# RWKV time mixing, layer norm, top-two mixture of experts, layer norm

A Trainium2 kernel in raw Bass, and a series of changes to it. Each change is traced through the code, then its result is given.

The kernel walks 32 slots, four 128-channel chunks for each of eight batches, and then a tail that finishes the last batches. The Tensor engine forms keys, values, receptances, projections and the expert products in eight named PSUM banks; Vector runs the scans, residual additions and gating; Scalar evaluates exponentials, logarithms and copies; GpSimd forms low parts, denominators and normalised tiles. A token tile is numbered 0 to 31, and `PARTS` groups tiles into nine feed-forward parts, the last batch giving parts `LAST` and `LAST + 1` of two tiles each. All buffers are allocated by hand, and each engine's program is ordered against the others only by counting semaphores, where a wait for a count stands for a particular tile, chunk or part.

## The inputs

The reference program's inputs, by name, type and shape:

~~~text
L0_attn_hidden: float32 [8, 512, 512]
L0_attn_time_decay: float32 [512]
L0_attn_time_first: float32 [512]
L0_attn_time_mix_key: float32 [1, 1, 512]
L0_attn_time_mix_value: float32 [1, 1, 512]
L0_attn_time_mix_receptance: float32 [1, 1, 512]
L0_attn_Wk: float32 [512, 512]
L0_attn_Wv: float32 [512, 512]
L0_attn_Wr: float32 [512, 512]
L0_attn_Wo: float32 [512, 512]
L0_ffn_router_w: float32 [8, 512]
L0_ffn_down_w: float32 [8, 16, 512]
L0_ffn_up_w: float32 [8, 512, 16]
~~~

## The kernel

This version passes the check below. Parts that the changes do not touch are left out, as marked.

~~~python
import math
from contextlib import ExitStack
import concourse.bass as bass
from concourse import mybir
F32 = mybir.dt.float32
F32R = mybir.dt.float32r
ALU = mybir.AluOpType
ACT = mybir.ActivationFunctionType
AX = mybir.AxisListType
NB, T, H = 8, 512, 512
C = H // 128
NT = T // 128
E, I = 8, 16
EI = E * I
HD = EI + E
U = NB * C
LAST = NB - 1
NEG = -1e38
EPS = 1e-5
NKT = 2 * C
NRW = 7
CLIP = 22.0
E_CLIP = math.exp(-CLIP)
TABLES = "natural_log_exp_and_others"
def rwkv_moe_postln(nc, x, xt, vec, wk, wv, wr, wo, dr, up, tri, out):
    with ExitStack() as ctx:
        def sb(name, shape, dt=F32):
            return ctx.enter_context(nc.sbuf_tensor(name, shape, dt))
        def bank(name):
            return ctx.enter_context(nc.psum_tensor(name, [128, 512], F32))
        def sem(name):
            return ctx.enter_context(nc.semaphore(name))
        WKH, WKL = sb("WKH", [128, C, H], F32R), sb("WKL", [128, C, H], F32R)
        WVH, WVL = sb("WVH", [128, C, H], F32R), sb("WVL", [128, C, H], F32R)
        WRH, WRL = sb("WRH", [128, C, H], F32R), sb("WRL", [128, C, H], F32R)
        WOH, WOL = sb("WOH", [128, C, H], F32R), sb("WOL", [128, C, H], F32R)
        DR = sb("DR", [128, C, HD])
        IDN = sb("IDN", [128, 128])
        TRI = sb("TRI", [128, E * E])
        VEC = sb("VEC", [128, 5, C])
        CST = sb("CST", [128, 7, C])
        sb("GAP0", [128, 48])
        XT = sb("XT", [128, C, T + 1])
        XN = [sb(f"XN{i}", [128, NT, H]) for i in range(2)]
        D = sb("D", [128, C, T])
        KT = sb("KT", [128, NKT, T])
        KH, KL = sb("KH", [128, C, T], F32R), sb("KL", [128, C, T], F32R)
        VH, VL = sb("VH", [128, C, T], F32R), sb("VL", [128, C, T], F32R)
        RH, RL = sb("RH", [128, C, T], F32R), sb("RL", [128, C, T], F32R)
        M = sb("M", [128, T + 1])
        sb("GAP1", [128, 8])
        EX = sb("EX", [128, 2, T])
        NUM, DEN = sb("NUM", [128, T + 1]), sb("DEN", [128, T + 1])
        NU, DQ = sb("NU", [128, T]), sb("DQ", [128, T])
        JUNK = sb("JUNK", [128, T])
        RW = sb("RW", [128, NRW, T])
        TH, TL = sb("TH", [128, C, 128], F32R), sb("TL", [128, C, 128], F32R)
        HS = [sb(f"HS{i}", [128, NT, HD]) for i in range(2)]
        GS = sb("GS", [128, 3, NT * E])
        GM = sb("GM", [128, 3, NT])
        SUM1, SQ1, LV1, RS1, NM1 = (sb(n + "1", [128, 3 * NT]) for n in ("SUM", "SQ", "LV", "RS", "NM"))
        ST, MV = sb("ST", [128, 7, 6]), sb("MV", [128, 7, 2])
        SQ2, LV2, RS2 = (sb(n + "2", [128, 3 * NT]) for n in ("SQ", "LV", "RS"))
        SUMU, NMU, ZERO = sb("SUMU", [128, 1]), sb("NMU", [128, 1]), sb("ZERO", [128, 1])
        sb("GAP2", [128, 8])
        with ExitStack() as shared:
            X1T, _, AGT, UP = (shared.enter_context(nc.sbuf_tensor(n, d, F32)) for n, d in
                               (("X1T", [128, C, T]), ("GAP3", [128, 16]), ("AGT", [128, T]), ("UP", [128, H])))
        AGL, AGH, _ = sb("AGL", [128, T], F32R), sb("AGH", [128, T], F32R), sb("X1U", [128, 2, T])
        sb("GAP4", [128, 16])
        UPH, UPL = sb("UPH", [128, H], F32R), sb("UPL", [128, H], F32R)
        PK = [bank("PK0"), bank("PK1")]
        PV, PR = bank("PV"), bank("PR")
        PP, PH, PT, PU = bank("PP"), bank("PH"), bank("PT"), bank("PU")
        UPT = KT[:, 1, :]
        TD, NTD, CC, QB = (CST[:, i, :] for i in range(4))
        KEPT = CST[:, 4:7, :]
        def full(b, which, c):
# ... lines 79 to 84 left out
            return KT[:, (C * (2 * (b - 1) + which) + c) % NKT, :]
        def xn_at(t):
            b, n = divmod(t, NT)
            return XT[:, n, 1:T + 1] if b == LAST else XN[b % 2][:, n, :]
        def col(t):
            b, n = divmod(t, NT)
            i = NT * (2 if b == LAST else b % 2) + n
            return slice(i, i + 1)
        STEPS = [(b, 0, NT) for b in range(LAST)] + [(LAST, 0, NT // 2), (LAST, NT // 2, NT)]
        spare = EX[:, :, :].rearrange("p a t -> p (a t)")
        def step_of(t):
            b, n = divmod(t, NT)
            return b + (b == LAST and n >= NT // 2)
# ... lines 98 to 114 left out
            def tiled(self, a):
                return a.rearrange("p (n h) -> p n h", n=self.n)
        PARTS = [Part(k) for k in range(len(STEPS))]
        def tail_bank(t, *banks):
            return banks[t % NT][:, :]
        def projected_at(t):
            if t // NT == LAST:
                return tail_bank(t, PP, PT, PK[0], PH)
            return (PU if t // NT == LAST - 1 and t % 2 else PP)[:, :]
        def turned_at(t):
            return tail_bank(t, PK[1], PV, PK[1], PV) if t // NT == LAST else PT[:, :]
# ... lines 126 to 130 left out
                return AGT[:, :].rearrange("p (c t) -> p c t", c=C)
            return X1T[:, 2 + t % 2, :].rearrange("p (c t) -> p c t", c=C)
        def hidden_at(t):
            return ((PR, PP)[t % 2] if t // NT == LAST else PH)[:, 0:HD]
        def up_at(t):
            if t // NT == LAST:
                return tail_bank(t, PT, PK[0], PK[1], PV)
            if t // NT == LAST - 1:
                return tail_bank(t, PV, PR, PP, PU)
            return tail_bank(t, PU, PH, PK[0], PU) if t // NT == LAST - 2 else PU[:, :]
        MEASURED = [NT * (LAST - 2) + 1, NT * LAST + 2, NT * LAST + 3]
        MEASURED1 = [NT * LAST + 1, NT * LAST + 3]
        FINISHED = [NT * LAST + 2, NT * LAST + 3]
        def normalised(t):
            return t + 1 - sum(m <= t for m in FINISHED)
        def squared(t, measured):
            return t + 1 - sum(m <= t for m in measured)
        def hs_at(t):
            p = PARTS[step_of(t)]
            return p.hs[:, t - p.tiles[0], :]
        FIRST, SPLIT = NT, NT * LAST
        ODD = 3 * C
        def by_pool(n):
            return n - (n >= ODD)
        def rw_at(u):
            b, c = divmod(u, C)
            return 2 * (C - 1) - c if b % 2 else c
        def half_at(b, c):
            return C - 1 - c if b % 2 else c
        def first_mix(which, c):
            return c + 1 + C * which if which == 2 else c + 1 + 2 * which + 2 * (c >= 2)
        def halved(t):
            return min(t, SPLIT) - FIRST
        def sems(names):
            return {n: sem("s_" + n) for n in names.split()}
# ... lines 166 to 171 left out
        SLOTS = range(U)
# ... lines 173 to 178 left out
        def batch(b):
            return 0 <= b < NB
        def gated(s):
            if s == U - 1:
                return LAST - 1
            return s // C - 2 if s % C == 1 and batch(s // C - 2) else None
        @block.sync
        def _(eng):
            def load_xt(b, c):
                if b:
                    eng.wait_ge(q["kt"], 3 * C * (b - 1) + 2 * C + c + 1)
                eng.dma_start(XT[:, c, 1:T + 1], xt[b, 128 * c:128 * c + 128, :]).then_inc(q[f"xt{c}"], 16)
            def load_xn(b, n):
                if b == LAST:
                    eng.wait_ge(q["kt"], 3 * C * NB)
                    eng.dma_start(XT[:, n, 1:T + 1], x[b, 128 * n:128 * n + 128, :]).then_inc(q[f"xt{n}"], 16)
                    return
# ... lines 196 to 199 left out
            def store(b, n):
                if NT * b + n == FINISHED[0]:
                    eng.wait_ge(q["fin"], 1)
                else:
                    eng.wait_ge(q["nrm2"], normalised(NT * b + n))
                eng.dma_start(out[b, 128 * n:128 * n + 128, :], xn_at(NT * b + n)).then_inc(q[f"out{n}"], 16)
            def load_w(dst, src, s, lo=0, hi=H):
                eng.dma_start(dst[:, :, lo:hi], src.rearrange("(c p) n -> p c n", p=128)[:, :, lo:hi])\
                   .then_inc(q[s], 16)
# ... lines 209 to 260 left out
        def _(eng):
# ... lines 262 to 290 left out
            def key(u):
                if u >= 2:
                    eng.wait_ge(q["num"], u - 1)
                last = split(PK[u % 2], (WKH, WKL), KH, KL, u, 0, "kc") if u >= C else whole(PK[u % 2], X1T, u, 0)
                last.then_inc(q["k"], 1)
            def value(u):
                eng.wait_ge(q["c"], u)
                last = split(PV, (WVH, WVL), VH, VL, u, 1, "vc") if u >= C else whole(PV, XN[0], u, 1)
                last.then_inc(q["v"], 1)
            def rec(u):
                eng.wait_ge(q["rw"], u)
                last = split(PR, (WRH, WRL), RH, RL, u, 2, "rc") if u >= C else whole(PR, XN[1], u, 2)
                last.then_inc(q["r"], 1)
            def by_high(t, chunks, high):
                for c in chunks:
                    eng.matmul(projected_at(t), high(c), WOH[:, c, :], start=(c == 0), stop=False)
                    eng.matmul(projected_at(t), high(c), WOL[:, c, :], start=False, stop=False)
            def by_low(t, chunks, low):
                for c in chunks:
                    last = eng.matmul(projected_at(t), low(c), WOH[:, c, :], start=False, stop=(c == C - 1))
                return last
# ... lines 312 to 334 left out
            def tokens(t):
                return slice(128 * (t % NT), 128 * (t % NT) + 128)
            def project_high(t):
                n = t % NT
                if n == 0:
                    eng.wait_ge(q["res"], NT * LAST)
                elif n == 1:
                    eng.wait_ge(q["x1t"], NT * LAST)
                elif n == 2:
                    eng.wait_ge(q["num"], U - 1)
                else:
                    eng.wait_ge(q["hc"], NT * LAST)
                eng.wait_ge(q["rh"], C - 1)
                by_high(t, range(C - 1), lambda c: KH[:, c, tokens(t)])
            def project_low(t):
                eng.wait_ge(q["rl7"], C - 1)
                by_low(t, range(C - 1), lambda c: KL[:, c, tokens(t)])
            def project_rest(t):
                eng.wait_ge(q["rh"], C)
                by_high(t, range(C - 1, C), lambda c: KH[:, c, tokens(t)])
                eng.wait_ge(q["rl7"], C)
                by_low(t, range(C - 1, C), lambda c: KL[:, c, tokens(t)]).then_inc(q["wo_"], 1)
            def turn(t):
                b, n = divmod(t, NT)
                if t == 0:
                    eng.wait_ge(q["idn"], 1)
                elif b < LAST:
                    eng.wait_ge(q["x1t"], t)
                elif n == 0:
                    eng.wait_ge(q["num"], U)
                elif n == 1:
                    eng.wait_ge(q["c"], U)
                else:
                    eng.wait_ge(q["x1t"], t - 1)
                eng.wait_ge(q["nrp"], t + 1)
                for c in range(C):
                    last = eng.transpose(turned_at(t)[:, 128 * c:128 * c + 128],
                                         xn_at(t)[:, 128 * c:128 * c + 128], IDN[:, :])
                last.then_inc(q["tr"], 1)
            def hidden(t):
                b, n = divmod(t, NT)
                if t == 0:
                    eng.wait_ge(q["dr"], 16)
                if b == LAST and n == 0:
                    eng.wait_ge(q["rw"], U)
                elif b == LAST and n == 1:
                    eng.wait_ge(q["res"], NT * LAST + 1)
                elif b == LAST:
                    eng.wait_ge(q["hc"], t - 1)
                elif t:
                    eng.wait_ge(q["hc"], t)
                eng.wait_ge(q["x1t"], t + 1)
                for c in range(C):
                    last = eng.matmul(hidden_at(t), x1t_at(t)[:, c, :], DR[:, c, :],
                                      start=(c == 0), stop=(c == C - 1))
                last.then_inc(q["h"], 1)
            def ffn_turn(k):
                p = PARTS[k]
                eng.wait_ge(q["agd"], k + 1)
                if k > LAST:
                    eng.wait_ge(q["res2"], NT * (LAST - 2) + 2)
                elif k == LAST:
                    eng.wait_ge(q["res2"], NT * (LAST - 2) + 3)
                elif k == LAST - 1:
                    eng.wait_ge(q["res"], NT * LAST + 2)
                elif k == LAST - 2:
                    eng.wait_ge(q["res"], NT * LAST)
                else:
                    eng.wait_ge(q["res2"], NT * k)
                for n in range(p.n):
                    o = slice(128 * n, 128 * n + 128)
                    last = eng.transpose(p.turned_at[:, o], p.s2[:, o], IDN[:, :])
                last.then_inc(q["agt"], 1)
            def ffn_up(t):
                b, n = divmod(t, NT)
                k = step_of(t)
                o = 128 * (t - PARTS[k].tiles[0])
                if t == 0:
                    eng.wait_ge(q["uph"], 1)
                    eng.wait_ge(q["upl"], 1)
                eng.wait_ge(q["agc"], k + 1)
                if k < LAST - 1 and o == 0:
                    eng.wait_ge(q["agl"], k + 1)
                if b == LAST and n == NT - 1:
                    eng.wait_ge(q["res2"], NT * (LAST - 1) + 1)
                elif b == LAST - 1 and n == 0:
                    eng.wait_ge(q["x1t"], NT * LAST + 4)
                elif b == LAST - 1 and n < NT - 1:
                    eng.wait_ge(q["hc"], NT * LAST + 2 + n)
                elif b == LAST - 2 and 0 < n < NT - 1:
                    eng.wait_ge(q["res"], NT * LAST + 5 - n)
                elif LAST - 2 <= b < LAST and n:
                    eng.wait_ge(q["res2"], NT * (LAST - 2) + (1 if b == LAST - 2 else NT))
                elif b < LAST:
                    eng.wait_ge(q["res2"], t)
                if k < LAST - 1:
                    eng.matmul(up_at(t), AGH[:, o:o + 128], UPH[:, :], start=True, stop=False)
                    eng.matmul(up_at(t), AGH[:, o:o + 128], UPL[:, :], start=False, stop=False)
                    last = eng.matmul(up_at(t), AGL[:, o:o + 128], UPH[:, :], start=False, stop=True)
                else:
                    eng.wait_ge(q["utc"], 1)
                    last = eng.matmul(up_at(t), PARTS[k].agt[:, o:o + 128], UPT, start=True, stop=True)
                last.then_inc(q["up_"], 1)
            eng.wait_ge(q["z0"], 1)
            for n in (T, T, T, T // 2):
                eng.matmul(PP[:, 0:n], RW[:, 0, 0:128], RW[:, 0, 0:n], start=True, stop=True)
            key(0)
            value(0)
            key(1)
            for s in SLOTS:
                b, j = divmod(s, C)
                t2, t3 = NT * (b - 2), NT * (b - 3)
                now, past = tiles_of(s), tiles_of(s - 1)
                if 0 < s < U - 1 and not C <= s <= C + 1:
                    key(s + 1)
                if s == C:
                    project(0)
                rec(s)
# ... lines 453 to 484 left out
                    ffn_up(t2)
            t5, t6, t7 = (NT * (LAST - i) for i in (2, 1, 0))
            hidden(t6 + 3)
            for t in range(t7, t7 + 3):
                project_high(t)
            for t in range(t7, t7 + 3):
                project_low(t)
            for t in range(t7, t7 + 3):
                project_rest(t)
            project_high(t7 + 3)
            project_low(t7 + 3)
            project_rest(t7 + 3)
            ffn_up(t5)
            turn(t7)
            ffn_up(t5 + 1)
            turn(t7 + 1)
            hidden(t7)
            turn(t7 + 2)
            ffn_turn(LAST - 1)
            hidden(t7 + 1)
            turn(t7 + 3)
            hidden(t7 + 2)
            ffn_up(t5 + 2)
            hidden(t7 + 3)
            ffn_up(t5 + 3)
            ffn_up(t6)
            ffn_turn(LAST)
            ffn_up(t6 + 1)
            ffn_up(t6 + 2)
            ffn_turn(LAST + 1)
            ffn_up(t6 + 3)
            for t in range(t7, NT * NB):
                ffn_up(t)
        @block.scalar
        def _(eng):
            eng.preload_act_table_set(TABLES)
            def act(s, *a, **k):
                eng.activation(*a, **k).then_inc(q[s], 1)
# ... lines 523 to 546 left out
            def log_g(u):
                eng.wait_ge(q["g"], u + 1)
                act("ln", PR[:, :], PR[:, :], ACT.Ln, scale=math.exp(CLIP))
            def factor(u):
                eng.wait_ge(q["ln"], u + 1)
                act("f", PR[:, :], PR[:, :], ACT.Exp, scale=-1.0)
            def highs(b, which, chunks=range(C)):
                high, done, freed = ((KH, "k", "kc"), (VH, "v", "vc"), (RH, "r", "rc"))[which]
                for c in chunks:
# ... lines 556 to 560 left out
                    act("hi", high[:, c, :], full(b, which, c), ACT.Copy)
            def spread(t):
                if t in MEASURED1:
                    i = MEASURED1.index(t)
                    eng.wait_ge(q["mv1"], i + 1)
                    act("lv1", LV1[:, col(t)], MV[:, 5 + i, 1:2], ACT.Ln, bias=EPS)
                else:
                    eng.wait_ge(q["res"], t + 1)
                    act("sq1", JUNK[:, :], xn_at(t), ACT.Square, bias=SUM1[:, col(t)], scale=-float(H),
                        accum_out=SQ1[:, col(t)])
                    eng.wait_ge(q["sq1"], squared(t, MEASURED1))
                    act("lv1", LV1[:, col(t)], SQ1[:, col(t)], ACT.Ln, bias=EPS, scale=float(H) ** -3)
                eng.wait_ge(q["lv1"], t + 1)
                act("rs1", RS1[:, col(t)], LV1[:, col(t)], ACT.Exp, scale=-0.5)
            def spread2(t, n=1):
                cols = slice(col(t).start, col(t).start + n)
                if t in MEASURED:
                    i = MEASURED.index(t)
                    eng.wait_ge(q["mv2"], i + n)
                    eng.activation(LV2[:, cols], MV[:, i:i + n, 1], ACT.Ln, bias=EPS).then_inc(q["lv2"], n)
                else:
                    for u in range(t, t + n):
                        eng.wait_ge(q["res2"], u + 1)
                        act("sq2", JUNK[:, :] if u == t else KT[:, 0, :], xn_at(u), ACT.Square, accum_out=SQ2[:, col(u)])
                    eng.wait_ge(q["sq2"], squared(t + n - 1, MEASURED))
                    eng.activation(LV2[:, cols], SQ2[:, cols], ACT.Ln, bias=EPS, scale=1.0 / H).then_inc(q["lv2"], n)
                eng.wait_ge(q["lv2"], t + n)
                eng.activation(RS2[:, cols], LV2[:, cols], ACT.Exp, scale=-0.5).then_inc(q["rs2"], n)
            def square2(t, junk):
                eng.wait_ge(q["res2"], t + 1)
                act("sq2", junk, xn_at(t), ACT.Square, accum_out=SQ2[:, col(t)])
            def root2(t, n):
                cols = slice(col(t).start, col(t).start + n)
                eng.wait_ge(q["sq2"], squared(t + n - 1, MEASURED))
                eng.activation(LV2[:, cols], SQ2[:, cols], ACT.Ln, bias=EPS, scale=1.0 / H).then_inc(q["lv2"], n)
                eng.wait_ge(q["lv2"], t + n)
                eng.activation(RS2[:, cols], LV2[:, cols], ACT.Exp, scale=-0.5).then_inc(q["rs2"], n)
            def turned(t):
                eng.wait_ge(q["tr"], t + 1)
                if t == NT * LAST:
                    eng.wait_ge(q["lo"], by_pool(3 * C * LAST))
                elif t == FIRST:
                    eng.wait_ge(q["wol"], 1)
                    eng.wait_ge(q["wol1"], 1)
                elif t and t < FIRST:
                    eng.wait_ge(q["h"], t)
                elif FIRST + 2 <= t < NT * LAST:
                    eng.wait_ge(q["h"], t - 1)
                act("x1t", x1t_at(t), turned_at(t).rearrange("p (c t) -> p c t", c=C), ACT.Copy)
# ... lines 610 to 615 left out
            def last_highs(*chunks):
                for c in chunks:
                    eng.wait_ge(q["k"], U)
                    eng.wait_ge(q["rw"], C * LAST + c + 1)
                    act("rh", KH[:, c, :], RW[:, rw_at(C * LAST + c), :], ACT.Copy)
            def hidden_copy(t):
                eng.wait_ge(q["h"], t + 1)
                act("hc", hs_at(t), hidden_at(t), ACT.Copy)
            def ffn_in(k):
                p = PARTS[k]
                eng.wait_ge(q["hc"], p.tiles[-1] + 1)
                eng.wait_ge(q["agd"], min(k, LAST))
                if k < LAST - 1:
                    eng.wait_ge(q["up_"], NT * k)
                elif k == LAST - 1:
                    eng.wait_ge(q["lo"], by_pool(3 * C * LAST))
                act("sa", p.tiled(p.s1), p.hs[:, :, 0:EI], ACT.Relu, bias=CLIP)
                eng.wait_ge(q["gd"], k + 1)
                act("gx", p.gs[0], p.gs[0], ACT.Exp)
                eng.wait_ge(q["sa"], k + 1)
                act("se", p.s1, p.s1, ACT.Exp, scale=-1.0)
                eng.wait_ge(q["se"], k + 1)
                act("sl", p.s1, p.s1, ACT.Ln, bias=1.0, scale=math.exp(CLIP))
                eng.wait_ge(q["sl"], k + 1)
                act("sg", p.s1, p.s1, ACT.Exp, scale=-1.0)
            def ffn_out(k):
                p = PARTS[k]
                eng.wait_ge(q["agt"], k + 1)
                if k < LAST - 1:
                    eng.wait_ge(q["up_"], NT * k)
                elif k == LAST - 1:
                    eng.wait_ge(q["rw"], U)
                act("agc", p.agt, p.turned_at, ACT.Copy)
# ... lines 649 to 655 left out
            def shifted(which, c):
                if which == 0:
                    eng.wait_ge(q[f"xt{c}"], 16)
                act("y", full(0, which, c), XT[:, c, 0:T], ACT.Copy, scale=KEPT[:, which, c:c + 1])
            eng.wait_ge(q["om"], 1)
            eng.wait_ge(q["cm"], 1)
            for c in (0, 1):
                shifted(0, c)
# ... lines 664 to 755 left out
                for t in past[1:] if s < U - 2 else []:
                    hidden_copy(t)
                if s == U - 2:
                    last_highs(0, 1)
                    ffn_out(b - 2)
            t5, t6, t7 = (NT * (LAST - i) for i in (2, 1, 0))
            last_highs(3)
            ffn_in(LAST - 1)
            spread(t7)
            spread(t7 + 1)
            spread(t7 + 2)
            turned(t7)
            spread(t7 + 3)
            turned(t7 + 1)
            hidden_copy(t7)
            turned(t7 + 2)
            ffn_out(LAST - 1)
            hidden_copy(t7 + 1)
            ffn_in(LAST)
            turned(t7 + 3)
            hidden_copy(t7 + 2)
            square2(t5, JUNK[:, :])
            hidden_copy(t7 + 3)
            ffn_in(LAST + 1)
            root2(t5, 1)
            spread2(t5 + 1)
            square2(t5 + 2, JUNK[:, :])
            ffn_out(LAST)
            square2(t5 + 3, KT[:, 0, :])
            root2(t5 + 2, 2)
            ffn_out(LAST + 1)
            spread2(t6, 2)
            spread2(t6 + 2, 2)
            spread2(t7, 2)
            spread2(t7 + 2)
            spread2(t7 + 3)
            eng.wait_ge(q["rs2"], NT * NB)
            act("fina", xn_at(t7 + 3), xn_at(t7 + 3), ACT.Copy, scale=RS2[:, col(t7 + 3)])
            eng.wait_ge(q["fina"], 1)
            eng.dma_start(out[LAST, 128 * 3:128 * 4, :], xn_at(t7 + 3)).then_inc(q["out3"], 16)
        @block.vector
        def _(eng):
            def scan_max(u):
                j = u % C
                eng.wait_ge(q["k"], u + 1)
                eng.wait_ge(q["w"], u)
                eng.tensor_tensor_scan(M[:, 1:T + 1], TD[:, j:j + 1].to_broadcast([128, T]), PK[u % 2][:, :], NEG,
                                       ALU.add, ALU.max).then_inc(q["m"], 1)
            def lead(u):
                j, pk = u % C, PK[u % 2]
                eng.wait_ge(q["m"], u + 1)
                eng.scalar_tensor_tensor(out=pk[:, :], in0=pk[:, :], scalar=NTD[:, j:j + 1],
                                         in1=M[:, 0:T], op0=ALU.add, op1=ALU.subtract).then_inc(q["w"], 1)
            def scan_den(u):
                eng.wait_ge(q["eb"], u + 1)
# ... lines 811 to 819 left out
            def value_now(u):
                eng.wait_ge(q["eq"], u + 1)
                eng.wait_ge(q["p"], u + 1)
                eng.tensor_tensor(PV[:, :], EX[:, 1, :], PV[:, :], ALU.mult).then_inc(q["bb"], 1)
# ... lines 824 to 828 left out
            def numerator(u):
                eng.wait_ge(q["num"], u + 1)
                eng.wait_ge(q["bb"], u + 1)
                eng.wait_ge(q["rw"], u)
                eng.tensor_tensor(NU[:, :], NUM[:, 0:T], PV[:, :], ALU.add).then_inc(q["c"], 1)
            def gate(u):
                eng.wait_ge(q["e"], u + 1)
                eng.wait_ge(q["t"], u + 1)
                eng.scalar_tensor_tensor(out=PR[:, :], in0=PR[:, :], scalar=E_CLIP, in1=DQ[:, :],
                                         op0=ALU.add, op1=ALU.mult).then_inc(q["g"], 1)
            def weigh(u):
                eng.wait_ge(q["f"], u + 1)
                eng.wait_ge(q["c"], u + 1)
                if u >= NRW:
# ... lines 843 to 845 left out
                    else:
                        eng.wait_ge(q["wo_"], over)
                eng.tensor_tensor(RW[:, rw_at(u), :], NU[:, :], PR[:, :], ALU.mult).then_inc(q["rw"], 1)
            def mix(b, which, c):
                eng.wait_ge(q["d"], C * (b - 1) + c + 1)
# ... lines 851 to 856 left out
                eng.scalar_tensor_tensor(out=full(b, which, c), in0=D[:, c, :], scalar=VEC[:, 2 + which, c:c + 1],
                                         in1=XT[:, c, 0:T], op0=ALU.mult, op1=ALU.add).then_inc(q["kt"], 1)
            def first_mixes(which, *chunks):
                for c in chunks:
                    eng.wait_ge(q["y"], first_mix(which, c))
                    eng.scalar_tensor_tensor(out=full(0, which, c), in0=XT[:, c, 1:T + 1], scalar=VEC[:, 2 + which, c:c + 1],
                                             in1=full(0, which, c), op0=ALU.mult, op1=ALU.add).then_inc(q["kt"], 1)
            def mixes(b, which, *chunks):
                if batch(b):
                    for c in chunks:
                        mix(b, which, c)
            def residual(t):
# ... lines 869 to 874 left out
                eng.scalar_tensor_tensor(out=xn_at(t), in0=projected_at(t), scalar=1.0, in1=xn_at(t), op0=ALU.mult,
                                         op1=ALU.add, accum_out=SUM1[:, col(t)]).then_inc(q["res"], 1)
            def residual2(t):
                eng.wait_ge(q["up_"], t + 1)
                eng.tensor_tensor(xn_at(t), up_at(t), xn_at(t), ALU.add).then_inc(q["res2"], 1)
            def moments(t):
                i = MEASURED1.index(t)
                eng.wait_ge(q["res"], t + 1)
                eng.bn_stats(ST[:, 5 + i, :], xn_at(t)).then_inc(q["st1"], 1)
                eng.wait_ge(q["st1"], i + 1)
                eng.bn_aggr(MV[:, 5 + i, :], ST[:, 5 + i, :]).then_inc(q["mv1"], 1)
            def finish(t):
                eng.wait_ge(q["rs2"], t + 1)
                eng.tensor_scalar(xn_at(t), xn_at(t), RS2[:, col(t)], None, ALU.mult).then_inc(q["fin"], 1)
            def moments2(t):
                i = MEASURED.index(t)
                eng.wait_ge(q["res2"], t + 1)
                eng.bn_stats(ST[:, i, :], xn_at(t)).then_inc(q["st2"], 1)
                eng.wait_ge(q["st2"], i + 1)
                eng.bn_aggr(MV[:, i, :], ST[:, i, :]).then_inc(q["mv2"], 1)
            def over(a, n):
                return a.unsqueeze(2).to_broadcast([128, n, E])
            def gate_scores(k):
                p = PARTS[k]
                eng.wait_ge(q["hc"], p.tiles[-1] + 1)
                eng.tensor_reduce(p.gm[0], p.hs[:, :, EI:HD], AX.X, ALU.max).then_inc(q["gm"], 1)
                eng.wait_ge(q["gm"], k + 1)
                eng.tensor_tensor(p.tiled(p.gs[0]), p.hs[:, :, EI:HD], over(p.gm[0], p.n), ALU.subtract)\
                   .then_inc(q["gd"], 1)
            def gate_top(k):
                p = PARTS[k]
                def pick(i):
                    return p.hs[:, :, EI:HD].unsqueeze(i).to_broadcast([128, p.n, E, E])
                gt, eq = (g.rearrange("p (n e f) -> p n e f", n=p.n, e=E) for g in (p.gt, p.eq))
                tri = TRI[:, :].rearrange("p (e f) -> p e f", e=E).unsqueeze(1).to_broadcast([128, p.n, E, E])
                if k == 0:
                    eng.wait_ge(q["tri"], 16)
                if k < LAST:
                    eng.wait_ge(q["agd"], k)
                if k < LAST - 1:
                    eng.wait_ge(q["up_"], NT * k)
                elif k == LAST - 1:
                    eng.wait_ge(q["lo"], by_pool(3 * C * LAST))
                eng.tensor_tensor(eq, pick(2), pick(3), ALU.is_equal).then_inc(q["ge"], 1)
                eng.tensor_tensor(gt, pick(2), pick(3), ALU.is_gt).then_inc(q["gt"], 1)
                eng.wait_ge(q["ge"], k + 1)
                eng.tensor_tensor(eq, eq, tri, ALU.mult).then_inc(q["gq"], 1)
                eng.wait_ge(q["gx"], k + 1)
                eng.tensor_reduce(p.gm[1], p.tiled(p.gs[0]), AX.X, ALU.add).then_inc(q["gs"], 1)
                eng.wait_ge(q["gq"], k + 1)
                eng.wait_ge(q["gt"], k + 1)
                eng.tensor_tensor(p.gt, p.gt, p.eq, ALU.add).then_inc(q["ga"], 1)
                eng.wait_ge(q["gs"], k + 1)
                eng.reciprocal(p.gm[2], p.gm[1]).then_inc(q["gr"], 1)
                eng.wait_ge(q["ga"], k + 1)
                eng.tensor_reduce(p.tiled(p.gs[2]), gt, AX.X, ALU.add).then_inc(q["gk"], 1)
                eng.wait_ge(q["gr"], k + 1)
                eng.tensor_tensor(p.tiled(p.gs[1]), p.tiled(p.gs[0]), over(p.gm[2], p.n), ALU.mult)\
                   .then_inc(q["gw"], 1)
                eng.wait_ge(q["gw"], k + 1)
                eng.wait_ge(q["gk"], k + 1)
                eng.scalar_tensor_tensor(out=p.gs[2], in0=p.gs[2], scalar=2.0, in1=p.gs[1],
                                         op0=ALU.is_lt, op1=ALU.mult).then_inc(q["gg"], 1)
            def gated_low(k):
                eng.wait_ge(q["agc"], k + 1)
                eng.tensor_tensor(AGL[:, :], PARTS[k].turned_at, AGH[:, :].bitcast(F32), ALU.subtract)\
                   .then_inc(q["agl"], 1)
            def silu_of(k):
                p = PARTS[k]
                eng.wait_ge(q["sg"], k + 1)
                eng.tensor_tensor(p.tiled(p.s1), p.tiled(p.s1), p.hs[:, :, 0:EI], ALU.mult).then_inc(q["sh"], 1)
            def silu_gated(k):
                p = PARTS[k]
                eng.wait_ge(q["sh"], k + 1)
                eng.wait_ge(q["gg"], k + 1)
                a, o = (s.rearrange("p (n i) -> p n i", i=I) for s in (p.s1, p.s2))
                eng.tensor_tensor(o, a, p.gs[2].unsqueeze(2).to_broadcast([128, p.n * E, I]), ALU.mult)\
                   .then_inc(q["agd"], 1)
            eng.memset(RW[:, 0, :], 0.0).then_inc(q["z0"], 1)
            eng.memset(M[:, 0:1], NEG).then_inc(q["z0"], 1)
            eng.memset(DEN[:, 0:1], 0.0).then_inc(q["z0"], 1)
            eng.memset(NUM[:, 0:1], 0.0).then_inc(q["z0"], 1)
            eng.wait_ge(q["z0"], 4)
            eng.wait_ge(q["vec"], 16)
            eng.tensor_scalar(KEPT, VEC[:, 2:5, :], -1.0, 1.0, ALU.mult, ALU.add).then_inc(q["om"], 1)
            eng.wait_ge(q["etd"], 1)
            eng.tensor_scalar(TD, NTD, -1.0, None, ALU.mult).then_inc(q["td"], 1)
            eng.wait_ge(q["td"], 1)
            eng.tensor_tensor(CC, TD, VEC[:, 1, :], ALU.add).then_inc(q["cc"], 1)
            eng.wait_ge(q["cc"], 1)
            eng.tensor_scalar(QB, CC, -1.0, CLIP, ALU.mult, ALU.add).then_inc(q["cc"], 1)
            first_mixes(0, 0, 1)
            first_mixes(1, 0, 1)
# ... lines 968 to 1046 left out
            silu_of(LAST - 1)
            residual(t7 + 3)
            moments(t7 + 3)
            silu_gated(LAST - 1)
            residual2(t5)
            residual2(t5 + 1)
            moments2(t5 + 1)
            gate_scores(LAST)
            gate_top(LAST)
            silu_of(LAST)
            silu_gated(LAST)
            residual2(t5 + 2)
            residual2(t5 + 3)
            gate_scores(LAST + 1)
            gate_top(LAST + 1)
            silu_of(LAST + 1)
            silu_gated(LAST + 1)
            for n in range(NT):
                residual2(t6 + n)
            residual2(t7)
            residual2(t7 + 1)
            residual2(t7 + 2)
            moments2(t7 + 2)
            residual2(t7 + 3)
            moments2(t7 + 3)
            finish(t7 + 2)
        @block.gpsimd
        def _(eng):
            def difference(b, c):
                eng.wait_ge(q[f"xt{c}"], 16 * (b + 1))
                if b >= 2:
# ... lines 1078 to 1082 left out
            def lows(b, which, chunks=range(C)):
                hi, lo = ((KH, KL), (VH, VL), (RH, RL))[which]
                for c in chunks:
# ... lines 1086 to 1088 left out
                    eng.tensor_tensor(lo[:, c, :], full(b, which, c), hi[:, c, :].bitcast(F32), ALU.subtract)\
                       .then_inc(q["lo"], 1)
            def silu(k):
                p = PARTS[k]
                eng.wait_ge(q["sg"], k + 1)
                eng.tensor_tensor(p.tiled(p.s1), p.tiled(p.s1), p.hs[:, :, 0:EI], ALU.mult).then_inc(q["sh"], 1)
                eng.wait_ge(q["sh"], k + 1)
                eng.wait_ge(q["gg"], k + 1)
                a, o = (s.rearrange("p (n i) -> p n i", i=I) for s in (p.s1, p.s2))
                eng.tensor_tensor(o, a, p.gs[2].unsqueeze(2).to_broadcast([128, p.n * E, I]), ALU.mult)\
                   .then_inc(q["agd"], 1)
            def low_of_tile(t):
                b, n = divmod(t, NT)
# ... lines 1102 to 1107 left out
            def last_lows(*chunks):
                for c in chunks:
                    eng.wait_ge(q["rh"], c + 1)
                    eng.tensor_tensor(KL[:, c, :], RW[:, rw_at(C * LAST + c), :], KH[:, c, :].bitcast(F32), ALU.subtract)\
                       .then_inc(q["rl7"], 1)
            def denominator(u):
                eng.wait_ge(q["den"], u + 1)
                eng.wait_ge(q["eq"], u + 1)
                eng.wait_ge(q["g"], u)
                eng.tensor_tensor(DQ[:, :], DEN[:, 0:T], EX[:, 1, :], ALU.add).then_inc(q["e"], 1)
            def normalise(t):
                i = MEASURED1.index(t) if t in MEASURED1 else None
                total, scale = (SUM1[:, col(t)], -1.0 / H) if i is None else (MV[:, 5 + i, 0:1], -1.0)
                eng.wait_ge(q["rs1"], t + 1)
                eng.tensor_scalar(NM1[:, col(t)], total, RS1[:, col(t)], scale, ALU.mult, ALU.mult)\
                   .then_inc(q["nm1"], 1)
                eng.wait_ge(q["nm1"], t + 1)
                eng.tensor_scalar(xn_at(t), xn_at(t), RS1[:, col(t)], NM1[:, col(t)], ALU.mult, ALU.add)\
                   .then_inc(q["nrp"], 1)
            def normalise2(t):
                eng.wait_ge(q["rs2"], t + 1)
                eng.tensor_scalar(xn_at(t), xn_at(t), RS2[:, col(t)], ZERO[:, :], ALU.mult, ALU.add)\
                   .then_inc(q["nrm2"], 1)
            eng.memset(XT[:, :, 0:1], 0.0).then_inc(q["cm"], 1)
            eng.memset(IDN[:, :], 0.0).then_inc(q["cm"], 1)
            eng.memset(ZERO[:, :], 0.0).then_inc(q["cm"], 1)
            eng.wait_ge(q["cm"], 3)
            eng.affine_select(out=IDN[:, :], in_=IDN[:, :], compare_op=ALU.not_equal, fill=1.0, base=0,
                              pattern=[[-1, 128]], channel_multiplier=1).then_inc(q["idn"], 1)
            def low_weights(i, *blocks):
                stage, high, low, done = ((X1T, WKH, WKL, "lwk"), (XN[0], WVH, WVL, "lwv"), (XN[1], WRH, WRL, "lwr"))[i]
                eng.wait_ge(q["hw"], i + 1)
                for j in blocks:
                    o = slice(128 * j, 128 * j + 128)
                    eng.tensor_tensor(low[:, :, o], stage[:, :, o], high[:, :, o].bitcast(F32), ALU.subtract)\
                       .then_inc(q[done], 1)
            for s in SLOTS:
# ... lines 1145 to 1198 left out
                if s == 2 * C:
                    eng.wait_ge(q["upx"], 1)
                    eng.tensor_scalar(NMU[:, :], SUMU[:, :], -1.0 / H, None, ALU.mult).then_inc(q["upm"], 1)
                    eng.wait_ge(q["upm"], 1)
                    eng.tensor_scalar(UP[:, :], UP[:, :], NMU[:, :], None, ALU.add).then_inc(q["upc"], 1)
                if s == 2 * C + 1:
                    eng.wait_ge(q["uph"], 1)
                    eng.tensor_tensor(UPL[:, :], UP[:, :], UPH[:, :].bitcast(F32), ALU.subtract).then_inc(q["upl"], 1)
                if s == U - 3:
                    eng.wait_ge(q["upt"], 16)
                    eng.tensor_scalar(UPT, UPT, NMU[:, :], None, ALU.add).then_inc(q["utc"], 1)
                if s == U - 2:
                    last_lows(0, 1)
            t5, t6, t7 = (NT * (LAST - i) for i in (2, 1, 0))
            last_lows(3)
            for n in range(NT):
                normalise(t7 + n)
            for t in range(t5, NT * NB):
                if t not in FINISHED:
                    normalise2(t)
def kernel(L0_attn_hidden, L0_attn_time_decay, L0_attn_time_first, L0_attn_time_mix_key,
           L0_attn_time_mix_value, L0_attn_time_mix_receptance, L0_attn_Wk, L0_attn_Wv, L0_attn_Wr,
           L0_attn_Wo, L0_ffn_router_w, L0_ffn_down_w, L0_ffn_up_w):
    import numpy as np
    import concourse.bacc as bacc
    from concourse.bass_utils import run_bass_kernel_spmd
    x = np.ascontiguousarray(L0_attn_hidden)
    rows = [np.asarray(a).reshape(C, 128) for a in
            (L0_attn_time_decay, L0_attn_time_first, L0_attn_time_mix_key, L0_attn_time_mix_value,
             L0_attn_time_mix_receptance)]
    down = np.asarray(L0_ffn_down_w).reshape(EI, H)
    arrays = {
        "x": x,
        "xt": np.ascontiguousarray(x.transpose(0, 2, 1)),
        "vec": np.ascontiguousarray(np.stack(rows).transpose(2, 0, 1)),
        "wk": np.ascontiguousarray(L0_attn_Wk),
        "wv": np.ascontiguousarray(L0_attn_Wv),
        "wr": np.ascontiguousarray(L0_attn_Wr),
        "wo": np.ascontiguousarray(L0_attn_Wo),
        "dr": np.ascontiguousarray(np.concatenate([down, np.asarray(L0_ffn_router_w)]).T),
        "up": np.ascontiguousarray(np.asarray(L0_ffn_up_w).transpose(0, 2, 1).reshape(EI, H)),
        "tri": np.broadcast_to(np.tril(np.ones((E, E), np.float32), -1).reshape(1, E * E), (128, E * E)).copy(),
    }
    nc = bacc.Bacc("TRN2", target_bir_lowering=False, num_devices=1, dynamic_dma_scratch_size=8192)
    args = [nc.dram_tensor("in_" + n, a.shape, mybir.dt.from_np(a.dtype), kind="ExternalInput").ap()
            for n, a in arrays.items()]
    out = nc.dram_tensor("out_0", (NB, T, H), F32, kind="ExternalOutput").ap()
    rwkv_moe_postln(nc, *args, out)
    r = run_bass_kernel_spmd(nc, [{"in_" + n: a for n, a in arrays.items()}], core_ids=[0])
    return r.results[0]["out_0"]
~~~

## The check

Each version is built for the chip and then run in the instruction-level simulator with its race detector on. The run must end, and the outputs must be finite and agree with the reference within bounds. A version can fail by a data race (a PSUM bank conflict among them), a semaphore race, a deadlock, NaN or inf, wrong values, a read of memory that it has not written, or a refusal by the build. The simulator fills memory that was never written with NaN and refuses most reads of bytes that still belong to an earlier tile.

## Change 1, to the kernel above

This one passes the check and is taken as given; some later changes start from it.

~~~diff
--- before.py
+++ after.py
@@ -137,8 +137,8 @@
                 return tail_bank(t, PT, PK[0], PK[1], PV)
             if t // NT == LAST - 1:
                 return tail_bank(t, PV, PR, PP, PU)
-            return tail_bank(t, PU, PH, PK[0], PU) if t // NT == LAST - 2 else PU[:, :]
-        MEASURED = [NT * (LAST - 2) + 1, NT * LAST + 2, NT * LAST + 3]
+            return tail_bank(t, PU, PK[0], PH, PU) if t // NT == LAST - 2 else PU[:, :]
+        MEASURED = [NT * (LAST - 2) + 1] + list(range(NT * LAST, NT * NB))
         MEASURED1 = [NT * LAST + 1, NT * LAST + 3]
         FINISHED = [NT * LAST + 2, NT * LAST + 3]
         def normalised(t):
@@ -392,9 +392,9 @@
                 p = PARTS[k]
                 eng.wait_ge(q["agd"], k + 1)
                 if k > LAST:
+                    eng.wait_ge(q["res2"], NT * (LAST - 2) + 3)
+                elif k == LAST:
                     eng.wait_ge(q["res2"], NT * (LAST - 2) + 2)
-                elif k == LAST:
-                    eng.wait_ge(q["res2"], NT * (LAST - 2) + 3)
                 elif k == LAST - 1:
                     eng.wait_ge(q["res"], NT * LAST + 2)
                 elif k == LAST - 2:
@@ -422,7 +422,7 @@
                 elif b == LAST - 1 and n < NT - 1:
                     eng.wait_ge(q["hc"], NT * LAST + 2 + n)
                 elif b == LAST - 2 and 0 < n < NT - 1:
-                    eng.wait_ge(q["res"], NT * LAST + 5 - n)
+                    eng.wait_ge(q["res"], NT * LAST + 2 + n)
                 elif LAST - 2 <= b < LAST and n:
                     eng.wait_ge(q["res2"], NT * (LAST - 2) + (1 if b == LAST - 2 else NT))
                 elif b < LAST:
@@ -500,17 +500,16 @@
             turn(t7 + 1)
             hidden(t7)
             turn(t7 + 2)
-            ffn_turn(LAST - 1)
             hidden(t7 + 1)
             turn(t7 + 3)
             hidden(t7 + 2)
+            hidden(t7 + 3)
+            ffn_turn(LAST - 1)
             ffn_up(t5 + 2)
-            hidden(t7 + 3)
             ffn_up(t5 + 3)
-            ffn_up(t6)
             ffn_turn(LAST)
-            ffn_up(t6 + 1)
-            ffn_up(t6 + 2)
+            for t in range(t6, t6 + 3):
+                ffn_up(t)
             ffn_turn(LAST + 1)
             ffn_up(t6 + 3)
             for t in range(t7, NT * NB):
@@ -768,27 +767,26 @@
             spread(t7 + 3)
             turned(t7 + 1)
             hidden_copy(t7)
+            square2(t5, JUNK[:, :])
             turned(t7 + 2)
+            hidden_copy(t7 + 1)
+            turned(t7 + 3)
+            ffn_in(LAST)
+            hidden_copy(t7 + 2)
+            hidden_copy(t7 + 3)
             ffn_out(LAST - 1)
-            hidden_copy(t7 + 1)
-            ffn_in(LAST)
-            turned(t7 + 3)
-            hidden_copy(t7 + 2)
-            square2(t5, JUNK[:, :])
-            hidden_copy(t7 + 3)
             ffn_in(LAST + 1)
             root2(t5, 1)
             spread2(t5 + 1)
             square2(t5 + 2, JUNK[:, :])
             ffn_out(LAST)
+            ffn_out(LAST + 1)
             square2(t5 + 3, KT[:, 0, :])
             root2(t5 + 2, 2)
-            ffn_out(LAST + 1)
             spread2(t6, 2)
             spread2(t6 + 2, 2)
             spread2(t7, 2)
-            spread2(t7 + 2)
-            spread2(t7 + 3)
+            spread2(t7 + 2, 2)
             eng.wait_ge(q["rs2"], NT * NB)
             act("fina", xn_at(t7 + 3), xn_at(t7 + 3), ACT.Copy, scale=RS2[:, col(t7 + 3)])
             eng.wait_ge(q["fina"], 1)
@@ -941,6 +939,8 @@
                    .then_inc(q["agl"], 1)
             def silu_of(k):
                 p = PARTS[k]
+                if k > LAST:
+                    eng.wait_ge(q["agd"], LAST + 1)
                 eng.wait_ge(q["sg"], k + 1)
                 eng.tensor_tensor(p.tiled(p.s1), p.tiled(p.s1), p.hs[:, :, 0:EI], ALU.mult).then_inc(q["sh"], 1)
             def silu_gated(k):
@@ -1053,18 +1053,18 @@
             moments2(t5 + 1)
             gate_scores(LAST)
             gate_top(LAST)
-            silu_of(LAST)
-            silu_gated(LAST)
+            gate_scores(LAST + 1)
             residual2(t5 + 2)
-            residual2(t5 + 3)
-            gate_scores(LAST + 1)
             gate_top(LAST + 1)
             silu_of(LAST + 1)
             silu_gated(LAST + 1)
+            residual2(t5 + 3)
             for n in range(NT):
                 residual2(t6 + n)
             residual2(t7)
+            moments2(t7)
             residual2(t7 + 1)
+            moments2(t7 + 1)
             residual2(t7 + 2)
             moments2(t7 + 2)
             residual2(t7 + 3)
@@ -1213,6 +1213,7 @@
             last_lows(3)
             for n in range(NT):
                 normalise(t7 + n)
+            silu(LAST)
             for t in range(t5, NT * NB):
                 if t not in FINISHED:
                     normalise2(t)
~~~

## Change 2, on top of change 1

~~~diff
--- before.py
+++ after.py
@@ -138,7 +138,7 @@
             if t // NT == LAST - 1:
                 return tail_bank(t, PV, PR, PP, PU)
             return tail_bank(t, PU, PK[0], PH, PU) if t // NT == LAST - 2 else PU[:, :]
-        MEASURED = [NT * (LAST - 2) + 1] + list(range(NT * LAST, NT * NB))
+        MEASURED = [NT * (LAST - 2) + 1, NT * LAST + 1, NT * LAST + 2, NT * LAST + 3]
         MEASURED1 = [NT * LAST + 1, NT * LAST + 3]
         FINISHED = [NT * LAST + 2, NT * LAST + 3]
         def normalised(t):
@@ -785,8 +785,8 @@
             root2(t5 + 2, 2)
             spread2(t6, 2)
             spread2(t6 + 2, 2)
-            spread2(t7, 2)
-            spread2(t7 + 2, 2)
+            spread2(t7)
+            spread2(t7 + 1, 3)
             eng.wait_ge(q["rs2"], NT * NB)
             act("fina", xn_at(t7 + 3), xn_at(t7 + 3), ACT.Copy, scale=RS2[:, col(t7 + 3)])
             eng.wait_ge(q["fina"], 1)
@@ -939,8 +939,6 @@
                    .then_inc(q["agl"], 1)
             def silu_of(k):
                 p = PARTS[k]
-                if k > LAST:
-                    eng.wait_ge(q["agd"], LAST + 1)
                 eng.wait_ge(q["sg"], k + 1)
                 eng.tensor_tensor(p.tiled(p.s1), p.tiled(p.s1), p.hs[:, :, 0:EI], ALU.mult).then_inc(q["sh"], 1)
             def silu_gated(k):
@@ -1053,6 +1051,8 @@
             moments2(t5 + 1)
             gate_scores(LAST)
             gate_top(LAST)
+            silu_of(LAST)
+            silu_gated(LAST)
             gate_scores(LAST + 1)
             residual2(t5 + 2)
             gate_top(LAST + 1)
@@ -1062,7 +1062,6 @@
             for n in range(NT):
                 residual2(t6 + n)
             residual2(t7)
-            moments2(t7)
             residual2(t7 + 1)
             moments2(t7 + 1)
             residual2(t7 + 2)
@@ -1213,7 +1212,6 @@
             last_lows(3)
             for n in range(NT):
                 normalise(t7 + n)
-            silu(LAST)
             for t in range(t5, NT * NB):
                 if t not in FINISHED:
                     normalise2(t)
~~~

The change returns the LAST part's silu to Vector, drops the agd wait in silu_of, and measures t7 by squares, with one spread2 covering the last three tiles. Two things are to be checked: whether spread2(t7 + 1, 3) reads the MV rows of its tiles after mv2 covers them, and whether sh and agd still count parts in order without that wait.

`MEASURED` now lists tiles 21, 29, 30 and 31, so the last three `moments2` calls fill `MV` rows 1 to 3 and bring `mv2` to 4. `spread2(t7 + 1, 3)` takes `i` = 1, waits for `i + n` = 4, and reads `MV[:, i:i + n, 1]`, exactly rows 1 to 3. Tile 28 is squared instead: `squared` asks 29 - 1 = 28, and the squares of tiles 0 to 28 without 21 are 28. `rs2` then steps to 29 and to 32, which meets `normalise2` of tile 29 at 30 and `finish(t7 + 2)` at 31.

With GpSimd's call gone, parts 6, 7 and 8 all sit in Vector's queue, which the Trainium skill ("PSUM — Partial Sum Buffer") gives as strict FIFO. `silu_gated(LAST)` waits for `sh` 8 before `silu_of(LAST + 1)` is reached, so part 8 cannot supply that count. Its `agd` comes behind the wait for `sh` 9, after part 7's. The `sg` 8 awaited comes from `ffn_in(LAST)`, whose `gd` 8 and `agd` 7 are produced earlier on Vector.

Verdict: it passes the check.

Result: the version passed the check.

## Change 3, on top of change 1

~~~diff
--- before.py
+++ after.py
@@ -415,14 +415,16 @@
                 eng.wait_ge(q["agc"], k + 1)
                 if k < LAST - 1 and o == 0:
                     eng.wait_ge(q["agl"], k + 1)
-                if b == LAST and n == NT - 1:
+                if b == LAST and n == 0:
+                    eng.wait_ge(q["res2"], NT * (LAST - 2) + 2)
+                elif b == LAST and n == NT - 1:
                     eng.wait_ge(q["res2"], NT * (LAST - 1) + 1)
                 elif b == LAST - 1 and n == 0:
                     eng.wait_ge(q["x1t"], NT * LAST + 4)
                 elif b == LAST - 1 and n < NT - 1:
                     eng.wait_ge(q["hc"], NT * LAST + 2 + n)
                 elif b == LAST - 2 and 0 < n < NT - 1:
-                    eng.wait_ge(q["res"], NT * LAST + 2 + n)
+                    eng.wait_ge(q["res"], NT * LAST + 1 + n)
                 elif LAST - 2 <= b < LAST and n:
                     eng.wait_ge(q["res2"], NT * (LAST - 2) + (1 if b == LAST - 2 else NT))
                 elif b < LAST:
@@ -436,11 +438,11 @@
                     last = eng.matmul(up_at(t), PARTS[k].agt[:, o:o + 128], UPT, start=True, stop=True)
                 last.then_inc(q["up_"], 1)
             eng.wait_ge(q["z0"], 1)
-            for n in (T, T, T, T // 2):
-                eng.matmul(PP[:, 0:n], RW[:, 0, 0:128], RW[:, 0, 0:n], start=True, stop=True)
+            for _ in range(4):
+                eng.matmul(PP[:, :], RW[:, 0, 0:128], RW[:, 0, :], start=True, stop=True)
             key(0)
+            key(1)
             value(0)
-            key(1)
             for s in SLOTS:
                 b, j = divmod(s, C)
                 t2, t3 = NT * (b - 2), NT * (b - 3)
@@ -491,25 +493,26 @@
                 project_low(t)
             for t in range(t7, t7 + 3):
                 project_rest(t)
+            ffn_up(t5)
             project_high(t7 + 3)
             project_low(t7 + 3)
             project_rest(t7 + 3)
-            ffn_up(t5)
             turn(t7)
-            ffn_up(t5 + 1)
+            ffn_turn(LAST - 1)
             turn(t7 + 1)
             hidden(t7)
+            ffn_up(t5 + 1)
             turn(t7 + 2)
             hidden(t7 + 1)
+            ffn_up(t5 + 2)
             turn(t7 + 3)
             hidden(t7 + 2)
+            ffn_up(t5 + 3)
             hidden(t7 + 3)
-            ffn_turn(LAST - 1)
-            ffn_up(t5 + 2)
-            ffn_up(t5 + 3)
+            ffn_up(t6)
             ffn_turn(LAST)
-            for t in range(t6, t6 + 3):
-                ffn_up(t)
+            ffn_up(t6 + 1)
+            ffn_up(t6 + 2)
             ffn_turn(LAST + 1)
             ffn_up(t6 + 3)
             for t in range(t7, NT * NB):
~~~

The change reorders the Tensor engine's start and tail, lowers the res counts awaited by two ffn_up calls, and adds a res2 wait for t7. Two things are to be checked: whether residual has read PK[0] and PH before ffn_up(t5 + 1) and ffn_up(t5 + 2) overwrite them, and whether every wait in the new order can be met by instructions not queued behind it.

`residual` reads tile 30 from `PK[0]` and tile 31 from `PH`. `ffn_up(t5 + 1)` and `ffn_up(t5 + 2)` overwrite them, and `NT * LAST + 1 + n` asks `res` 30 and 31, one short of each reader. Both calls, however, now follow `ffn_turn(LAST - 1)`, which waits for `agd` 7. That count comes from `silu_gated(LAST - 1)`, queued on Vector behind `moments(t7 + 3)`, whose first wait is for `res` 32. The Trainium skill ("PSUM — Partial Sum Buffer") has MATMULs start and complete in program order, so both reads precede both writes.

At the start `key(1)` skips the `num` wait under `if u >= 2`, and `value(0)` asks `c` 0. `ffn_up(t5)`, now ahead of `project_high(t7 + 3)`, asks `agc` 6, given by `ffn_out(b - 2)` in slot `U - 2`, and `agl` 6 and `res2` 20, whose Vector work is queued before `residual(t7 + 3)`. `ffn_turn(LAST - 1)` needs `residual(t7 + 3)`, whose `project_rest(t7 + 3)` is ahead. `ffn_up(t6)` needs `agc` 7 from `ffn_out(LAST - 1)`, behind `hidden_copy(t7 + 3)` on Scalar; `hidden(t7 + 3)` is ahead. `ffn_in(LAST)`, in the same Scalar queue, needs `gd` 8 behind `residual2(t5 + 1)`, and `ffn_up(t5 + 1)` is ahead. The added `res2` 22 was already awaited in `ffn_turn(LAST)`.

Verdict: it passes the check.

Result: the version passed the check.

## Change 4, to the kernel above

~~~diff
--- before.py
+++ after.py
@@ -39,7 +39,7 @@
         TRI = sb("TRI", [128, E * E])
         VEC = sb("VEC", [128, 5, C])
         CST = sb("CST", [128, 7, C])
-        sb("GAP0", [128, 48])
+        POWER = sb("POWER", [128, 48])[:, 0:2]
         XT = sb("XT", [128, C, T + 1])
         XN = [sb(f"XN{i}", [128, NT, H]) for i in range(2)]
         D = sb("D", [128, C, T])
@@ -588,13 +588,7 @@
                 eng.activation(RS2[:, cols], LV2[:, cols], ACT.Exp, scale=-0.5).then_inc(q["rs2"], n)
             def square2(t, junk):
                 eng.wait_ge(q["res2"], t + 1)
-                act("sq2", junk, xn_at(t), ACT.Square, accum_out=SQ2[:, col(t)])
-            def root2(t, n):
-                cols = slice(col(t).start, col(t).start + n)
-                eng.wait_ge(q["sq2"], squared(t + n - 1, MEASURED))
-                eng.activation(LV2[:, cols], SQ2[:, cols], ACT.Ln, bias=EPS, scale=1.0 / H).then_inc(q["lv2"], n)
-                eng.wait_ge(q["lv2"], t + n)
-                eng.activation(RS2[:, cols], LV2[:, cols], ACT.Exp, scale=-0.5).then_inc(q["rs2"], n)
+                act("sq2", junk, xn_at(t), ACT.Square, scale=float(H) ** -0.5, accum_out=SQ2[:, col(t)])
             def turned(t):
                 eng.wait_ge(q["tr"], t + 1)
                 if t == NT * LAST:
@@ -762,10 +756,8 @@
             last_highs(3)
             ffn_in(LAST - 1)
             spread(t7)
-            spread(t7 + 1)
             spread(t7 + 2)
             turned(t7)
-            spread(t7 + 3)
             turned(t7 + 1)
             hidden_copy(t7)
             turned(t7 + 2)
@@ -777,18 +769,12 @@
             square2(t5, JUNK[:, :])
             hidden_copy(t7 + 3)
             ffn_in(LAST + 1)
-            root2(t5, 1)
-            spread2(t5 + 1)
             square2(t5 + 2, JUNK[:, :])
             ffn_out(LAST)
             square2(t5 + 3, KT[:, 0, :])
-            root2(t5 + 2, 2)
             ffn_out(LAST + 1)
-            spread2(t6, 2)
-            spread2(t6 + 2, 2)
-            spread2(t7, 2)
-            spread2(t7 + 2)
-            spread2(t7 + 3)
+            for t in range(t6, t7 + 2):
+                square2(t, (JUNK[:, :], KT[:, 0, :])[t % 2])
             eng.wait_ge(q["rs2"], NT * NB)
             act("fina", xn_at(t7 + 3), xn_at(t7 + 3), ACT.Copy, scale=RS2[:, col(t7 + 3)])
             eng.wait_ge(q["fina"], 1)
@@ -1118,12 +1104,29 @@
             def normalise(t):
                 i = MEASURED1.index(t) if t in MEASURED1 else None
                 total, scale = (SUM1[:, col(t)], -1.0 / H) if i is None else (MV[:, 5 + i, 0:1], -1.0)
+                if i is not None:
+                    eng.wait_ge(q["mv1"], i + 1)
+                    eng.tensor_scalar(LV1[:, col(t)], MV[:, 5 + i, 1:2], EPS, None, ALU.add).then_inc(q["lv1"], 1)
+                    eng.wait_ge(q["lv1"], t + 1)
+                    eng.tensor_tensor(RS1[:, col(t)], LV1[:, col(t)], POWER[:, 0:1], ALU.pow).then_inc(q["rs1"], 1)
                 eng.wait_ge(q["rs1"], t + 1)
                 eng.tensor_scalar(NM1[:, col(t)], total, RS1[:, col(t)], scale, ALU.mult, ALU.mult)\
                    .then_inc(q["nm1"], 1)
                 eng.wait_ge(q["nm1"], t + 1)
                 eng.tensor_scalar(xn_at(t), xn_at(t), RS1[:, col(t)], NM1[:, col(t)], ALU.mult, ALU.add)\
                    .then_inc(q["nrp"], 1)
+            def root2(t, n):
+                cols = slice(col(t).start, col(t).start + n)
+                if t in MEASURED:
+                    i = MEASURED.index(t)
+                    eng.wait_ge(q["mv2"], i + n)
+                    spread = MV[:, i:i + n, 1]
+                else:
+                    eng.wait_ge(q["sq2"], squared(t + n - 1, MEASURED))
+                    spread = SQ2[:, cols]
+                eng.tensor_scalar(LV2[:, cols], spread, EPS, None, ALU.add).then_inc(q["lv2"], n)
+                eng.wait_ge(q["lv2"], t + n)
+                eng.tensor_tensor(RS2[:, cols], LV2[:, cols], POWER[:, 0:n], ALU.pow).then_inc(q["rs2"], n)
             def normalise2(t):
                 eng.wait_ge(q["rs2"], t + 1)
                 eng.tensor_scalar(xn_at(t), xn_at(t), RS2[:, col(t)], ZERO[:, :], ALU.mult, ALU.add)\
@@ -1131,7 +1134,8 @@
             eng.memset(XT[:, :, 0:1], 0.0).then_inc(q["cm"], 1)
             eng.memset(IDN[:, :], 0.0).then_inc(q["cm"], 1)
             eng.memset(ZERO[:, :], 0.0).then_inc(q["cm"], 1)
-            eng.wait_ge(q["cm"], 3)
+            eng.memset(POWER, -0.5).then_inc(q["cm"], 1)
+            eng.wait_ge(q["cm"], 4)
             eng.affine_select(out=IDN[:, :], in_=IDN[:, :], compare_op=ALU.not_equal, fill=1.0, base=0,
                               pattern=[[-1, 128]], channel_multiplier=1).then_inc(q["idn"], 1)
             def low_weights(i, *blocks):
@@ -1213,9 +1217,16 @@
             last_lows(3)
             for n in range(NT):
                 normalise(t7 + n)
-            for t in range(t5, NT * NB):
-                if t not in FINISHED:
-                    normalise2(t)
+            root2(t5, 1)
+            normalise2(t5)
+            root2(t5 + 1, 1)
+            normalise2(t5 + 1)
+            for t in (t5 + 2, t6, t6 + 2, t7):
+                root2(t, 2)
+                normalise2(t)
+                normalise2(t + 1)
+            root2(t7 + 2, 1)
+            root2(t7 + 3, 1)
 def kernel(L0_attn_hidden, L0_attn_time_decay, L0_attn_time_first, L0_attn_time_mix_key,
            L0_attn_time_mix_value, L0_attn_time_mix_receptance, L0_attn_Wk, L0_attn_Wv, L0_attn_Wr,
            L0_attn_Wo, L0_ffn_router_w, L0_ffn_down_w, L0_ffn_up_w):
~~~

The change moves most of the tail's inverse square roots from Scalar to GpSimd, using pow with a POWER constant, and scales square2's input. Two things are to be checked: whether the lv1 and rs1 counts awaited in normalise and spread identify the intended tile when Scalar and GpSimd both increment them, and whether every SQ2 column that root2 reads holds a mean of squares.

`MEASURED1` holds tiles 29 and 31. Scalar keeps `spread(t7)` and `spread(t7 + 2)`, while `normalise` on GpSimd now makes `LV1` and `RS1` of the other two. Tile 28 takes `lv1` to 29. For tile 29 GpSimd writes `LV1[:, col(t)]`, adds one and waits for 30. Scalar's next `lv1` is the `Ln` of tile 30, which after `spread(t7)` waits for `res` 31 and Scalar's own `sq1` 30. The projection of tile 30 is queued before `turn(t7)`, so that path never passes through GpSimd's tile 29. Scalar's increment can therefore be the one that makes 30, and `ALU.pow` starts on a count that does not prove tile 29's column is written. `rs1` 30 has the same defect against Scalar's `Exp` of tile 30, but both of its producers stand behind `lv1` waits, so `lv1` is met first.

`square2` scales by `float(H) ** -0.5`, so its sum is a mean of squares. It runs for tiles 20, 22, 23 and 24 to 29; `root2` takes 21, 30 and 31 from `MV`. Those columns hold, and the unordered `lv1` count remains.

Verdict: it fails with a semaphore race.

Result: the version failed with a semaphore race.

~~~text
SemaphoreRace: Activation (I-4214) increments semaphore 182:s_lv1 from 30 to 31 and is not ordered after Pool (I-6570)'s wait for it >= 30, which can be met by Pool (I-6568) (incremented it to 30) and also by this update: on hardware the wait may pass after either.
~~~

## Change 5, on top of change 1

~~~diff
--- before.py
+++ after.py
@@ -939,8 +939,6 @@
                    .then_inc(q["agl"], 1)
             def silu_of(k):
                 p = PARTS[k]
-                if k > LAST:
-                    eng.wait_ge(q["agd"], LAST + 1)
                 eng.wait_ge(q["sg"], k + 1)
                 eng.tensor_tensor(p.tiled(p.s1), p.tiled(p.s1), p.hs[:, :, 0:EI], ALU.mult).then_inc(q["sh"], 1)
             def silu_gated(k):
~~~

The change removes from silu_of the wait on agd that Vector made before its multiplication for part LAST + 1. Two things are to be checked: whether the sh count awaited by silu(LAST) on GpSimd proves that its own write to p.s1 is complete, and whether the agd count awaited by ffn_turn(LAST) proves that part LAST's p.s2 is written.

GpSimd's `silu(LAST)` multiplies into `p.s1`, adds one to `sh`, and waits for `sh` 8 before it reads `p.s1` again. Without the removed line, Vector's `silu_of(LAST + 1)` waits only for `sg` 9. `ffn_in(LAST + 1)` supplies it after `hc` 32, `gd` 9 and `agd` `min(k, LAST)` = 7, none of which `silu(LAST)` produces. Ahead on Vector, `residual2(t5 + 2)` needs `ffn_up(t5 + 2)`, queued before `ffn_turn(LAST)`, so that path does not reach GpSimd's `silu(LAST)` either. Vector's multiplication can thus add the eighth `sh` while GpSimd's is still running, and GpSimd's wait passes without proof that its own `p.s1` is complete.

`ffn_turn(LAST)` takes `agd` 8 as part `LAST`. `silu_gated(LAST + 1)` waits for `sh` 9 and `gg` 9, which include GpSimd's first multiplication but not its second. Vector can give the eighth `agd`, and the transpose would read part `LAST`'s `p.s2` before it is written. That second fault lies behind the `sh` waits of both engines, so the `sh` count is broken first.

Verdict: it fails with a semaphore race.

Result: the version failed with a semaphore race.

~~~text
SemaphoreRace: DVE (I-5883) increments semaphore 206:s_sh from 8 to 9 and is not ordered after Pool (I-6616)'s wait for it >= 8, which can be met by Pool (I-6614) (incremented it to 8) and also by this update: on hardware the wait may pass after either.
~~~
